# A change to a kernel

A Trainium2 kernel in Tile for eight cores. Each change is traced through the code before it is run; then its result is given, and at the end why.

## The inputs

From the reference program:

~~~python
kernel_name = 'mk_seq_preln_d1_jaxref_r4_e9ffb5'
~~~

The reference program's inputs, by name, type and shape, before any split over the cores:

~~~text
L0_attn_x: bfloat16 [2, 2048, 256]
L0_attn_Wq: bfloat16 [256, 256]
L0_attn_bq: bfloat16 [256]
L0_attn_Wk: bfloat16 [256, 256]
L0_attn_bk: bfloat16 [256]
L0_attn_Wv: bfloat16 [256, 256]
L0_attn_bv: bfloat16 [256]
L0_attn_Wo: bfloat16 [256, 256]
L0_attn_bo: bfloat16 [256]
L0_attn_decay_params: bfloat16 [16, 2]
L0_attn_mix_weights: bfloat16 [16, 2]
L0_ffn_W1: bfloat16 [1024, 256]
L0_ffn_b1: bfloat16 [1024]
L0_ffn_W2: bfloat16 [256, 1024]
L0_ffn_b2: bfloat16 [256]
~~~

## The kernel

This version passes the check below.

~~~python
from concourse import mybir, bass
F = mybir.dt.float32
B = mybir.dt.bfloat16
A = mybir.AluOpType
AF = mybir.ActivationFunctionType
AX = mybir.AxisListType
ET = mybir.EngineType
PSUM = bass.MemoryType.PSUM
SHIFT = 50.0
EPS = 1e-5
def input_shard_spec():
    g = ("core_b", "hbm")
    return {
        "L0_attn_Wq": (g, None), "L0_attn_Wk": (g, None), "L0_attn_Wv": (g, None),
        "L0_attn_bq": (g,), "L0_attn_bk": (g,),
        "L0_attn_decay_params": (g, None), "L0_attn_mix_weights": (g, None),
    }
def kernel(tc, ins, outs):
    nc = tc.nc
    out = outs[0]
    x = ins["L0_attn_x"]
    G = [list(range(8))]
    pools = []
    def pool(**kw):
        p = tc.tile_pool(**kw)
        pools.append(p)
        return p.__enter__()
    cst = pool(name="cst", bufs=1)
    wrk = pool(name="wrk", bufs=2)
    ppool = pool(name="pp", bufs=6)
    spool = pool(name="sps", bufs=2, space=PSUM)
    opool = pool(name="ops", bufs=1, space=PSUM)
    mpool = pool(name="mps", bufs=1, space=PSUM)
    def misc(shape, dt=F, name="m"):
        return mpool.tile(shape, dt, name=name, tag="misc")
    nmm = [0]
    class PE:
        @staticmethod
        def matmul(*a, **k):
            nmm[0] += 1
            return nc.tensor.matmul(*a, **k)
        @staticmethod
        def transpose(*a, **k):
            nmm[0] += 1
            return nc.tensor.transpose(*a, **k)
    pid = nc.sync.partition_id()
    bat = (pid >> 2).with_bounds(min_val=0, max_val=1)
    xb = [cst.tile([128, 4, 256], B, name=f"xb{i}") for i in range(4)]
    xv = x.rearrange("b (n t p) c -> (b n) p t c", n=4, t=4, p=128)
    def load_x(i):
        nc.sync.dma_start(out=xb[i][:], in_=xv[bass.ds(bat * 4 + i, 1)].rearrange("o p t c -> (o p) t c"))
    def vec(name):
        return ins["L0_" + name].rearrange("(o c) -> o c", o=1)
    pf = cst.tile([128, 2, 4, 2], B, name="pf")
    wqkv = cst.tile([64, 3, 256], B, name="wqkv")
    brow = cst.tile([128, 2, 64], B, name="brow")
    load_x(0)
    for k, nm in enumerate(("decay_params", "mix_weights")):
        nc.scalar.dma_start(out=pf[:, k].rearrange("p h n -> p (h n)"),
                            in_=ins["L0_attn_" + nm].rearrange("(o h) n -> o (h n)", o=1).broadcast_to([128, 8]))
    nc.scalar.dma_start(out=wqkv[:, 1, :], in_=ins["L0_attn_Wk"][:, :])
    nc.scalar.dma_start(out=wqkv[:, 0, :], in_=ins["L0_attn_Wq"][:, :])
    nc.scalar.preload_act_table_set("natural_log_exp_and_others")
    nc.gpsimd.dma_start(out=brow[:, 1, :], in_=vec("attn_bk").broadcast_to([128, 64]))
    nc.gpsimd.dma_start(out=brow[:, 0, :], in_=vec("attn_bq").broadcast_to([128, 64]))
    nc.gpsimd.dma_start(out=wqkv[:, 2, :], in_=ins["L0_attn_Wv"][:, :])
    for i in range(1, 4):
        load_x(i)
    wo_ld = cst.tile([128, 2, 256], B, name="wo_ld")
    nc.sync.dma_start(out=wo_ld[:], in_=ins["L0_attn_Wo"].rearrange("(a p) c -> p a c", p=128))
    w1_ld = cst.tile([128, 8, 256], B, name="w1_ld")
    nc.sync.dma_start(out=w1_ld[:], in_=ins["L0_ffn_W1"].rearrange("(a p) c -> p a c", p=128))
    w2_ld = cst.tile([128, 2, 1024], B, name="w2_ld")
    nc.sync.dma_start(out=w2_ld[:], in_=ins["L0_ffn_W2"].rearrange("(a p) c -> p a c", p=128))
    borow = cst.tile([1, 256], B, name="borow")
    bvrow = cst.tile([1, 16, 16], B, name="bvrow")
    b1row = cst.tile([8, 128], B, name="b1row")
    b2row = cst.tile([1, 256], B, name="b2row")
    nc.sync.dma_start(out=borow[:], in_=vec("attn_bo"))
    nc.sync.dma_start(out=bvrow[:].rearrange("p a b -> p (a b)"), in_=vec("attn_bv"))
    nc.sync.dma_start(out=b1row[:], in_=ins["L0_ffn_b1"].rearrange("(k p) -> k p", p=128))
    nc.sync.dma_start(out=b2row[:], in_=vec("ffn_b2"))
    xres = cst.tile([128, 4, 256], B, name="xres")
    for b in range(2):
        nc.sync.dma_start(
            out=xres[64 * b:64 * b + 64],
            in_=x[b].rearrange("(i r t) c -> r t i c", i=4, r=8, t=64)[bass.ds(pid, 1)].rearrange(
                "o t i c -> (o t) i c"))
    ident = cst.tile([128, 128], B, name="ident")
    onesb = cst.tile([128, 512], B, name="onesb")
    epst = cst.tile([128, 1], F, name="epst")
    tio = cst.tile([128, 512], F, name="tio")
    tir = cst.tile([128, 512], F, name="tir")
    dio = cst.tile([128, 128], F, name="dio")
    dab = cst.tile([128, 128], F, name="dab")
    vaug = cst.tile([128, 16, 4, 32], B, name="vaug")
    nc.vector.memset(onesb[:], 1.0)
    nc.vector.memset(epst[:], EPS)
    nc.gpsimd.affine_select(out=ident[:], in_=onesb[:, 0:128], pattern=[[-1, 128]], compare_op=A.is_equal,
                            fill=0.0, base=0, channel_multiplier=1)
    nc.gpsimd.iota(dio[:], pattern=[[1, 128]], base=0, channel_multiplier=-1, allow_small_or_imprecise_dtypes=True)
    nc.gpsimd.iota(tio[:], pattern=[[1, 512]], base=0, channel_multiplier=0, allow_small_or_imprecise_dtypes=True)
    nc.gpsimd.iota(tir[:], pattern=[[-1, 512]], base=512, channel_multiplier=0, allow_small_or_imprecise_dtypes=True)
    nc.vector.memset(vaug[:, :, :, 16:32], 1.0)
    qraw = [cst.tile([128, 512], B, name=f"qraw{i}") for i in range(4)]
    qup = [cst.tile([128, 512], B, name=f"qup{i}") for i in range(4)]
    qdn = [cst.tile([128, 512], B, name=f"qdn{i}") for i in range(4)]
    qdg = [cst.tile([128, 4, 512], B, name=f"qdg{i}") for i in range(4)]
    kraw = [cst.tile([128, 512], B, name=f"kraw{i}") for i in range(4)]
    k1a = [cst.tile([128, 512], B, name=f"k1a{i}") for i in range(4)]
    k1b = [cst.tile([128, 512], B, name=f"k1b{i}") for i in range(4)]
    xnT = [cst.tile([128, 2, 512], B, name=f"xnT{i}") for i in range(4)]
    ka = {}
    kb = {}
    wT = cst.tile([128, 2, 2, 4, 2, 16], B, name="wT")
    wvT = cst.tile([128, 2, 64], B, name="wvT")
    UP = cst.tile([128, 512], B, name="UP")
    DN = cst.tile([128, 512], B, name="DN")
    C = cst.tile([128, 2], F, name="C")
    mask = cst.tile([128, 4, 128], F, name="mask")
    woT = cst.tile([128, 4, 256], B, name="woT")
    w1T = cst.tile([128, 2, 1024], B, name="w1T")
    w2T = cst.tile([128, 8, 256], B, name="w2T")
    xrb = cst.tile([128, 4, 256], F, name="xrb")
    b2b = cst.tile([128, 256], F, name="b2b")
    b1c = cst.tile([128, 8], F, name="b1c")
    lnst = [cst.tile([128, 4, 6], F, name=f"lnst{i}") for i in range(4)]
    lnmv = cst.tile([128, 4, 4, 2], F, name="lnmv")
    lnrs = cst.tile([128, 4, 4], F, name="lnrs")
    xn = [cst.tile([128, 4, 256], B, name=f"xn{i}") for i in range(4)]
    def stats(i):
        for t in range(4):
            nc.vector.bn_stats(lnst[i][:, t, :], xb[i][:, t, :])
        for t in range(4):
            nc.vector.bn_aggr(lnmv[:, i, t, :], lnst[i][:, t, :])
    def rstd(i):
        nc.scalar.activation(lnrs[:, i, :], lnmv[:, i, :, 1], AF.Ln, bias=epst[:])
        nc.scalar.activation(lnrs[:, i, :], lnrs[:, i, :], AF.Exp, scale=-0.5)
    def norm(i):
        for t in range(4):
            nc.vector.tensor_scalar(xn[i][:, t, :], xb[i][:, t, :], lnmv[:, i, t, 0:1], lnrs[:, i, t:t + 1],
                                    A.subtract, A.mult)
    pcol = cst.tile([128, 8], F, name="pcol")
    mix4, qbc, kbc = pcol[:, 4:5], pcol[:, 2:3], pcol[:, 3:4]
    def prep_start():
        V = nc.vector
        pr = cst.tile([128, 2, 4, 2], F, name="pr")
        dpc = cst.tile([128, 4, 2], F, name="dpc")
        mxx = cst.tile([128, 4, 1], F, name="mxx")
        mex = cst.tile([128, 4, 2], F, name="mex")
        eex = cst.tile([128, 4, 2], F, name="eex")
        msum = cst.tile([128, 4, 1], F, name="msum")
        sel8 = cst.tile([128, 8], F, name="sel8")
        sel64 = cst.tile([128, 4, 16], F, name="sel64")
        psel = cst.tile([128, 2, 8], F, name="psel")
        bsel = cst.tile([128, 2, 64], F, name="bsel")
        V.tensor_scalar(dpc[:], pf[:, 0], 0.01, 0.9999, A.max, A.min)
        nc.scalar.activation(pr[:, 0], dpc[:], AF.Ln)
        V.tensor_tensor(mxx[:], pf[:, 1, :, 0:1], pf[:, 1, :, 1:2], A.max)
        V.tensor_tensor(mex[:], pf[:, 1], mxx[:].broadcast_to([128, 4, 2]), A.subtract)
        nc.scalar.activation(eex[:], mex[:], AF.Exp)
        V.tensor_reduce(sel8[:], ident[:].rearrange("p (k d) -> p k d", d=16), AX.X, A.add)
        V.tensor_tensor(msum[:], eex[:, :, 0:1], eex[:, :, 1:2], A.add)
        nc.scalar.activation(msum[:], msum[:], AF.Ln)
        idv = ident[:].rearrange("p (h n d) -> p h n d", h=4, n=2)
        V.tensor_tensor(sel64[:], idv[:, :, 0, :], idv[:, :, 1, :], A.add)
        V.tensor_tensor(pr[:, 1], mex[:], msum[:].broadcast_to([128, 4, 2]), A.subtract)
        prv = pr[:].rearrange("p k h n -> p k (h n)")
        V.tensor_tensor(psel[:], prv, sel8[:].unsqueeze(1).broadcast_to([128, 2, 8]), A.mult)
        V.tensor_reduce(pcol[:, 0:2], psel[:], AX.X, A.add)
        lncol = pcol[:, 0:1]
        nc.scalar.activation(UP[:], tio[:], AF.Exp, scale=lncol)
        V.scalar_tensor_tensor(dab[:], dio[:], -1.0, dio[:], A.mult, A.max)
        stats(0)
        rstd(0)
        nc.scalar.activation(mix4, pcol[:, 1:2], AF.Exp, bias=-1.3862943611198906)
        nc.scalar.activation(DN[:], tir[:], AF.Exp, scale=lncol)
        mk8 = cst.tile([128, 4, 2, 128], F, name="mk8")
        for h in range(2):
            for n in range(2):
                nc.scalar.activation(mk8[:, h, n], dab[:], AF.Exp, scale=pr[:, 0, h, n:n + 1],
                                     bias=pr[:, 1, h, n:n + 1])
        wps = spool.tile([128, 3, 512], F, name="wps", tag="S")
        wpb = wps[:, 0, :].bitcast(B)
        for _ in range(8):
            warm(wps[:, 1, :])
        for i in (1, 0):
            for e in range(2):
                o = (i * 2 + e) * 64
                PE.transpose(wpb[:, o:o + 64], wqkv[:, i, e * 128:e * 128 + 128], ident[0:64, 0:64])
        src = wpb[:, 0:256].rearrange("p (a h d) -> p a h d", a=4, h=4)
        wTv = wT[:].rearrange("p a b h n d -> p (a b) h n d")
        for n in range(2):
            V.tensor_copy(wTv[:, :, :, n, :], src)
        for _ in range(8):
            warm(wps[:, 1, :])
        norm(0)
        ps = spool.tile([128, 3, 512], F, name="ps0", tag="S")
        tp, qp, kp = ps[:, 0, :].bitcast(B), ps[:, 1, :], ps[:, 2, :]
        for t in range(4):
            for e in range(2):
                o = e * 512 + t * 128
                PE.transpose(tp[:, o:o + 128], xn[0][:, t, e * 128:e * 128 + 128], ident[:])
        V.tensor_tensor(bsel[:], brow[:], sel64[:].rearrange("p h d -> p (h d)").unsqueeze(1).broadcast_to(
            [128, 2, 64]), A.mult)
        V.tensor_copy(xnT[0][:, 0, :], tp[:, 0:512])
        nc.scalar.activation(xnT[0][:, 1, :], tp[:, 512:1024], AF.Copy)
        V.tensor_reduce(pcol[:, 2:4], bsel[:], AX.X, A.add)
        for kind, pp in ((1, kp), (0, qp)):
            for e in range(2):
                PE.matmul(pp, lhsT=wT[:, kind, e].rearrange("p h n d -> p (h n d)"),
                                 rhs=xnT[0][:, e, :], start=(e == 0), stop=(e == 1))
        stats(1)
        for h in range(2, 4):
            for n in range(2):
                nc.scalar.activation(mk8[:, h, n], dab[:], AF.Exp, scale=pr[:, 0, h, n:n + 1],
                                     bias=pr[:, 1, h, n:n + 1])
        V.tensor_scalar(kraw[0][:], kp, kbc, mix4, A.add, A.mult)
        nc.scalar.activation(qraw[0][:], qp, AF.Identity, bias=qbc)
        diag_k(0, V)
        for e in range(2):
            o = (4 + e) * 64
            PE.transpose(wpb[:, o:o + 64], wqkv[:, 2, e * 128:e * 128 + 128], ident[0:64, 0:64])
        V.tensor_tensor(mask[:], mk8[:, :, 0, :], mk8[:, :, 1, :], A.add)
        diag_q(0, V)
        V.tensor_copy(wvT[:].rearrange("p a b -> p (a b)"), wpb[:, 256:384])
        rstd(1)
        nc.scalar.activation(C[:, 0:1], lncol, AF.Exp, scale=512.0)
        nc.scalar.activation(C[:, 1:2], lncol, AF.Exp, scale=1024.0)
        norm(1)
    def warm(ps, n=512):
        PE.matmul(ps[:, 0:n], lhsT=onesb[:, 0:128], rhs=onesb[:, 0:n], start=True, stop=True)
    def diag_k(i, eng):
        kv4 = kraw[i][:].rearrange("p (a c) -> p a c", a=4)
        eng.tensor_tensor(k1a[i][:].rearrange("p (a c) -> p a c", a=4), kv4,
                          DN[:, 384:512].unsqueeze(1).broadcast_to([128, 4, 128]), A.mult)
        eng.tensor_tensor(k1b[i][:].rearrange("p (a c) -> p a c", a=4), kv4,
                          UP[:, 0:128].unsqueeze(1).broadcast_to([128, 4, 128]), A.mult)
    def diag_q(i, eng):
        for c in range(4):
            if c < 3:
                eng.tensor_tensor(qdg[i][:, c, 128 * (c + 1):512], qraw[i][:, 128 * (c + 1):512],
                                  UP[:, 0:128 * (3 - c)], A.mult)
            if c > 0:
                eng.tensor_tensor(qdg[i][:, c, 0:128 * c], qraw[i][:, 0:128 * c],
                                  DN[:, 512 - 128 * c:512], A.mult)
    def kver(i, a, m):
        d = ka if a else kb
        if (i, 0) not in d:
            t = cst.tile([128, 512], B, name=f"k{'a' if a else 'b'}{i}_0")
            nc.vector.tensor_tensor(t[:], kraw[i][:], DN[:] if a else UP[:], A.mult)
            d[i, 0] = t
        if (i, m) not in d:
            t = cst.tile([128, 512], B, name=f"k{'a' if a else 'b'}{i}_{m}")
            nc.vector.tensor_scalar(t[:], d[i, 0][:], C[:, m - 1:m], None, A.mult)
            d[i, m] = t
    def vproj(i):
        vp = misc([128, 4, 64], name="vp")
        for t in range(4):
            for e in range(2):
                PE.matmul(vp[:, t, :], lhsT=xnT[i][:, e, t * 128:t * 128 + 128], rhs=wvT[:, e, :],
                                 start=(e == 0), stop=(e == 1))
        return nc.vector.tensor_copy(vaug[:, 4 * i:4 * i + 4, :, 0:16], vp[:].rearrange("p t (h d) -> p t h d", h=4))
    def prep_k(i):
        if i > 1:
            norm(i)
        tp = misc([128, 512], name="tp")[:].bitcast(B)
        for e in range(2):
            for t in range(4):
                o = e * 512 + t * 128
                PE.transpose(tp[:, o:o + 128], xn[i][:, t, e * 128:e * 128 + 128], ident[:])
            if e == 0:
                yield
        nc.vector.tensor_copy(xnT[i][:, 0, :], tp[:, 0:512])
        nc.vector.tensor_copy(xnT[i][:, 1, :], tp[:, 512:1024])
        yield
        pp = misc([128, 512], name="pp")[:]
        for e in range(2):
            PE.matmul(pp, lhsT=wT[:, 1, e].rearrange("p h n d -> p (h n d)"), rhs=xnT[i][:, e, :],
                             start=(e == 0), stop=(e == 1))
            if e == 0:
                yield
        nc.vector.tensor_scalar(kraw[i][:], pp, kbc, mix4, A.add, A.mult)
        kver(i, False, i - 1)
        yield
        late[0] = vproj(i)
        yield
    def prep_q(i):
        pp = misc([128, 512], name="pq")[:]
        for e in range(2):
            PE.matmul(pp, lhsT=wT[:, 0, e].rearrange("p h n d -> p (h n d)"), rhs=xnT[i][:, e, :],
                             start=(e == 0), stop=(e == 1))
            if e == 0:
                yield
        nc.vector.tensor_scalar(qraw[i][:], pp, qbc, None, A.add)
        nc.vector.tensor_tensor(qup[i][:], qraw[i][:], UP[:], A.mult)
        if i < 3:
            nc.vector.tensor_tensor(qdn[i][:], qraw[i][:], DN[:], A.mult)
        diag_k(i, nc.gpsimd)
        diag_q(i, nc.gpsimd)
        for X in range(i):
            kver(X, True, i - X - 1)
        for X in range(i + 1, 4):
            kver(X, False, X - i - 1)
        yield
    quant = {}
    def quantise(nm, w_ld):
        w = w_ld[:].rearrange("p a b -> p (a b)")
        asum = cst.tile([128, 4], F, name="asum" + nm)
        for k in range(4):
            with tc.issue_after(late[0].ins):
                nc.vector.tensor_reduce(asum[:, k:k + 1], w[:, 512 * k:512 * k + 512], AX.X, A.add,
                                        apply_absolute_value=True)
            if k % 2:
                yield
        ahl = cst.tile([128, 2, 4], B, name="ahl" + nm)
        nc.vector.tensor_copy(ahl[:, 0], asum[:])
        nc.vector.tensor_tensor(ahl[:, 1], asum[:], ahl[:, 0], A.subtract)
        yield
        ps = misc([128, 8], name="gps")
        PE.matmul(ps[:], lhsT=onesb[:, 0:128], rhs=ahl[:].rearrange("p a b -> p (a b)"), start=True, stop=True)
        gsum = cst.tile([128, 1], F, name="gsum" + nm)
        nc.vector.tensor_reduce(gsum[:], ps[:], AX.X, A.add)
        thr = cst.tile([128, 2], F, name="thr" + nm)
        nc.vector.tensor_scalar(thr[:, 0:1], gsum[:], 0.5 / 262144.0, 0.5 * EPS, A.mult, A.add)
        nc.vector.tensor_scalar(thr[:, 1:2], thr[:, 0:1], -1.0, None, A.mult)
        neg = wrk.tile([128, 2048], B, name="neg")
        pos = wrk.tile([128, 2048], B, name="pos")
        for k in range(4):
            s = slice(512 * k, 512 * k + 512)
            nc.vector.tensor_scalar(neg[:, s], w[:, s], thr[:, 1:2], None, A.is_lt)
            nc.vector.scalar_tensor_tensor(pos[:, s], w[:, s], thr[:, 0:1], neg[:, s], A.is_gt, A.subtract)
            yield
        quant[nm] = pos
    def prep_wo():
        wop = cst.tile([128, 2, 16, 32], B, name="wop")
        nc.gpsimd.memset(wop[:], 0.0)
        nc.gpsimd.tensor_copy(wop[:, :, :, 0:16], wo_ld[:].rearrange("p a (h d) -> p a h d", h=16))
        bvp = cst.tile([1, 16, 32], B, name="bvp")
        nc.gpsimd.memset(bvp[:], 0.0)
        nc.gpsimd.tensor_copy(bvp[:, :, 0:16], bvrow[:])
        yield
        ps = misc([128, 512], name="wops")[:].bitcast(B)
        for g in range(4):
            for a in range(2):
                o = g * 256 + a * 128
                PE.transpose(ps[:, o:o + 128], wop[:, a, 4 * g:4 * g + 4, :].rearrange("p h d -> p (h d)"),
                                    ident[:])
            if g == 1:
                yield
        nc.vector.tensor_copy(woT[:].rearrange("p a b -> p (a b)"), ps)
        yield
        ps = misc([128, 512], name="bps")[:]
        for g in range(4):
            PE.matmul(ps[:, g:g + 1], lhsT=bvp[:, 4 * g:4 * g + 4, :].rearrange("p h d -> p (h d)"),
                             rhs=onesb[0:1, 0:1], start=True, stop=True)
        PE.matmul(ps[:, 8:16], lhsT=b1row[:], rhs=ident[0:8, 0:8], start=True, stop=True)
        PE.matmul(ps[:, 256:512], lhsT=onesb[0:1, 0:128], rhs=b2row[:], start=True, stop=True)
        bvc = cst.tile([128, 4], B, name="bvc")
        nc.vector.tensor_copy(bvc[:], ps[:, 0:4])
        nc.vector.tensor_copy(b1c[:], ps[:, 8:16])
        nc.vector.tensor_copy(b2b[:], ps[:, 256:512])
        yield
        ps = misc([128, 256], name="bps2")[:]
        PE.matmul(ps, lhsT=onesb[0:1, 0:128], rhs=borow[:], start=True, stop=False)
        for g in range(4):
            PE.matmul(ps, lhsT=bvc[:, g:g + 1].broadcast_to([128, 128]), rhs=woT[:, g, :], start=False,
                             stop=(g == 3))
        bob = cst.tile([128, 256], F, name="bob")
        nc.vector.tensor_copy(bob[:], ps)
        for i in range(4):
            nc.gpsimd.tensor_tensor(xrb[:, i, :], xres[:, i, :], bob[:], A.add)
        yield
    def prep_w1():
        pos = quant["1"]
        for hf in range(2):
            ps = misc([128, 512], name="wtp")[:].bitcast(B)
            for k in range(8):
                PE.transpose(ps[:, k * 128:k * 128 + 128],
                                    pos[:, k * 256 + hf * 128:k * 256 + hf * 128 + 128], ident[:])
                if k == 3:
                    yield
            for k in range(2):
                nc.vector.tensor_copy(w1T[:, hf, 512 * k:512 * k + 512], ps[:, 512 * k:512 * k + 512])
            yield
    def prep_w2():
        pos = quant["2"]
        for hf in range(2):
            ps = misc([128, 512], name="wtp")[:].bitcast(B)
            for k in range(8):
                ft, dh = hf * 4 + k // 2, k % 2
                PE.transpose(ps[:, k * 128:k * 128 + 128],
                                    pos[:, dh * 1024 + ft * 128:dh * 1024 + ft * 128 + 128], ident[:])
                if k == 3:
                    yield
            for k in range(2):
                nc.vector.tensor_copy(w2T[:, hf * 4 + 2 * k:hf * 4 + 2 * k + 2, :].rearrange("p a b -> p (a b)"),
                                      ps[:, 512 * k:512 * k + 512])
            yield
    oT = [cst.tile([128, 16, 32], B, name=f"oT{i}") for i in range(2)]
    for t in oT:
        nc.gpsimd.memset(t[:], 0.0)
    snd = [cst.tile([128, 8, 64], B, name=f"snd{i}") for i in range(4)]
    rcv = [cst.tile([128, 8, 64], B, name=f"rcv{i}") for i in range(4)]
    fin = [cst.tile([128, 256], B, name=f"fin{i}") for i in range(4)]
    gat = [cst.tile([128, 8, 256], B, name=f"gat{i}") for i in range(4)]
    units = [(I, J, h) for I in range(4) for J in range(16) for h in range(4)]
    groups = [units[k:k + 3] for k in range(0, len(units), 3)]
    opsum = {}
    def scores(gi, filled):
        sp = spool.tile([128, 3, 512], F, name="sp", tag="S")
        diag = {}
        if not filled:
            warm(sp[:, 0, :])
        warm(sp[:, 1, :], 256)
        for u, (I, J, h) in enumerate(groups[gi]):
            X, c = J // 4, J % 4
            hs = slice(32 * h, 32 * h + 32)
            cs = slice(128 * c, 128 * c + 128)
            if X < I:
                PE.matmul(sp[:, u, :], lhsT=ka[X, I - X - 1][hs, cs], rhs=qup[I][hs, :], start=True, stop=True)
            elif X > I:
                PE.matmul(sp[:, u, :], lhsT=kb[X, X - I - 1][hs, cs], rhs=qdn[I][hs, :], start=True, stop=True)
            else:
                PE.matmul(sp[:, u, cs], lhsT=kraw[X][hs, cs], rhs=qraw[I][hs, cs], start=True, stop=True)
                if c < 3:
                    PE.matmul(sp[:, u, 128 * (c + 1):512], lhsT=k1a[X][hs, cs],
                                     rhs=qdg[I][hs, c, 128 * (c + 1):512], start=True, stop=True)
                if c > 0:
                    PE.matmul(sp[:, u, 0:128 * c], lhsT=k1b[X][hs, cs],
                                     rhs=qdg[I][hs, c, 0:128 * c], start=True, stop=True)
                diag.setdefault(c, []).append((u, h))
        with tc.high_priority():
            for c, lst in diag.items():
                u0, h0 = lst[0]
                n = len(lst)
                v = sp[:, u0:u0 + n, 128 * c:128 * c + 128]
                nc.vector.tensor_tensor(v, v, mask[:, h0:h0 + n, :], A.mult)
        return sp
    def expo(gi, sp):
        n = len(groups[gi])
        p = ppool.tile([128, 3, 512], B, name="p")
        nc.scalar.activation(p[:, 0:n, :], sp[:, 0:n, :], AF.Exp, bias=-SHIFT)
        return p
    def pv(batch):
        for (I, J, h), p, u in batch:
            if (J, h) == (0, 0):
                opsum[I] = opool.tile([128, 512], F, name="ops")
            PE.matmul(opsum[I][32 * h:32 * h + 32, :], lhsT=vaug[:, J, h, :], rhs=p[:, u, :],
                             start=(J == 0), stop=(J == 15), skip_group_check=True)
            if (J, h) == (15, 3):
                finish_attn(I)
    def finish_attn(I):
        with tc.high_priority():
            t1 = wrk.tile([128, 16, 32], F, name="t1")
            nc.vector.transpose(t1[:].rearrange("p a b -> p (a b)"), opsum[I][:])
            rl = wrk.tile([128, 16], F, name="rl")
            nc.vector.reciprocal(rl[:], t1[:, :, 16])
            nc.vector.tensor_tensor(oT[I % 2][:, :, 0:16], t1[:, :, 0:16],
                                    rl[:].unsqueeze(2).broadcast_to([128, 16, 16]), A.mult)
            nc.vector.transpose(snd[I][:].rearrange("p a b -> p (a b)"),
                                oT[I % 2][:].rearrange("p a b -> p (a b)"))
            inc = cc.remote_dma_broadcast_einops(rcv[I][:], snd[I][:], remote_sem=cc.sems[I],
                                                 rearrange="R p S f -> S p R f")
            cc.wait_inc(cc.sems[I], inc, acquire=[rcv[I][:]])
    def ffn(I):
        last = I == 3
        if last:
            sa = spool.tile([128, 3, 512], F, name="fa", tag="S")
            sb_ = spool.tile([128, 3, 512], F, name="fb", tag="S")
        yp = sa[:, 0, 0:256] if last else misc([128, 256], name="yp")[:]
        for g in range(4):
            for b in range(2):
                pr = slice(64 * b, 64 * b + 64)
                PE.matmul(yp[pr, :], lhsT=rcv[I][:, 4 * b + g, :], rhs=woT[:, g, :], start=(g == 0),
                                 stop=(g == 3), skip_group_check=True)
            if g == 1:
                yield
        x1 = wrk.tile([128, 256], F, name="x1")
        nc.vector.tensor_tensor(x1[:], yp, xrb[:, I, :], A.add)
        st = wrk.tile([128, 6], F, name="st2")
        mv = wrk.tile([128, 2], F, name="mv2")
        rs = wrk.tile([128, 1], F, name="rs2")
        nc.vector.bn_stats(st[:], x1[:])
        nc.vector.bn_aggr(mv[:], st[:])
        x1b = wrk.tile([128, 256], F, name="x1b")
        nc.gpsimd.tensor_tensor(x1b[:], x1[:], b2b[:], A.add)
        yield
        yield
        nc.scalar.activation(rs[:], mv[:, 1:2], AF.Ln, bias=epst[:])
        nc.scalar.activation(rs[:], rs[:], AF.Exp, scale=-0.5)
        z = wrk.tile([128, 256], B, name="z")
        nc.vector.tensor_scalar(z[:], x1[:], mv[:, 0:1], rs[:], A.subtract, A.mult)
        yield
        zp = (sa[:, 1, :] if last else misc([128, 512], name="zp")[:]).bitcast(B)
        for e in range(2):
            PE.transpose(zp[:, e * 128:e * 128 + 128], z[:, e * 128:e * 128 + 128], ident[:])
        zT = wrk.tile([128, 2, 128], B, name="zT")
        nc.vector.tensor_copy(zT[:].rearrange("p a b -> p (a b)"), zp[:, 0:256])
        yield
        hT = wrk.tile([128, 8, 128], B, name="hT")
        for hf in range(2):
            hp = (sa[:, 2, :], sb_[:, 0, :])[hf] if last else misc([128, 512], name="hp")[:]
            for k in range(4):
                ft = hf * 4 + k
                o = hp[:, k * 128:k * 128 + 128]
                for e in range(2):
                    PE.matmul(o, lhsT=w1T[:, e, ft * 128:ft * 128 + 128], rhs=zT[:, e, :], start=(e == 0),
                                     stop=(e == 1))
                if k == 1:
                    yield
            for k in range(4):
                ft = hf * 4 + k
                o = hp[:, k * 128:k * 128 + 128]
                if last and k % 2:
                    nc.scalar.activation(hT[:, ft, :], o, AF.Relu, bias=b1c[:, ft:ft + 1])
                else:
                    nc.vector.tensor_scalar(hT[:, ft, :], o, b1c[:, ft:ft + 1], 0.0, A.add, A.max)
            yield
        o2 = sb_[:, 1, 0:256] if last else misc([128, 256], name="o2")[:]
        for ft in range(8):
            PE.matmul(o2, lhsT=hT[:, ft, :], rhs=w2T[:, ft, :], start=(ft == 0), stop=(ft == 7))
            if ft in (1, 3, 5):
                yield
        nc.vector.tensor_tensor(fin[I][:], o2, x1b[:], A.add)
        inc = cc.remote_dma_broadcast_einops(gat[I][:], fin[I][:], remote_sem=cc.sems[4 + I],
                                             repeat="R p f -> S p R f")
        cc.wait_inc(cc.sems[4 + I], inc, acquire=[gat[I][:]])
        for b in range(2):
            (nc.sync if b == 0 or not last else nc.scalar).dma_start(
                out=out[b, 512 * I:512 * I + 512, :].rearrange("(r t) c -> t r c", r=8),
                in_=gat[I][64 * b:64 * b + 64])
        yield
    with tc.collective(replica_groups=G, shared_outs=[t[:] for t in rcv + gat], sems=8) as cc, \
            tc.manual_schedule(engines={ET.PE, ET.Activation}):
        with tc.manual_schedule(engines={ET.DVE}):
            prep_start()
            stats(2)
            stats(3)
        nc.vector.tensor_tensor(qdn[0][:], qraw[0][:], DN[:], A.mult)
        late = [None]
        fill = []
        def chain():
            vproj(0)
            yield
            for g in ([prep_k(1), prep_k(2), prep_k(3), prep_q(1), prep_wo(), quantise("1", w1_ld), quantise("2", w2_ld),
                       prep_q(2), prep_w1(), prep_w2(), prep_q(3)]):
                yield from g
        bg = chain()
        done = {"bg": False}
        filled = [False]
        def step():
            filled[0] = False
            if not done["bg"]:
                try:
                    n0 = nmm[0]
                    next(bg)
                    filled[0] = nmm[0] > n0
                    return
                except StopIteration:
                    done["bg"] = True
            while ready:
                try:
                    n0 = nmm[0]
                    next(ready[0])
                    filled[0] = nmm[0] > n0
                    return
                except StopIteration:
                    ready.pop(0)
        ready = []
        pvq = []
        waiting = []
        ng = len(groups)
        fin_step = {}
        for gi in range(ng):
            sp = scores(gi, filled[0])
            p = expo(gi, sp)
            if gi == 1:
                rstd(2)
            if gi == 2:
                rstd(3)
            waiting.append((gi, [(u, p, k) for k, u in enumerate(groups[gi])]))
            while waiting and waiting[0][0] <= gi - 2:
                pvq.extend(waiting.pop(0)[1])
            if len(pvq) >= 4:
                b, pvq = pvq[:4], pvq[4:]
                pv(b)
                for (I, J, h), _, _ in b:
                    if (J, h) == (15, 3):
                        fin_step[I] = gi
            for I, s in list(fin_step.items()):
                if gi >= s + 4:
                    ready.append(ffn(I))
                    del fin_step[I]
            step()
            if gi in (1, 3):
                step()
        for _, l in waiting:
            pvq.extend(l)
        while pvq:
            b, pvq = pvq[:4], pvq[4:]
            pv(b)
        for g in ready:
            for _ in g:
                pass
        for _ in ffn(3):
            pass
    for p in reversed(pools):
        p.__exit__(None, None, None)
~~~

## The check

Each version is built for the chip and then run in the instruction-level simulator with its race detector on. The run must end, and the outputs must be finite and agree with the reference within bounds. A version can fail by a data race, a semaphore race, a deadlock, NaN or inf, wrong values, a read of memory that it has not written, or a refusal by the build. The simulator fills memory that was never written with NaN and refuses most reads of bytes that still belong to an earlier tile. Tile gives a tile its slot at its first write; tiles of one tag take their slots in the order in which the code first writes them, while other ready work may be reordered; a deadlock over slots is found when the kernel is built. The race detector takes semaphore waits and drains, with what follows from them, as order. Queue order serves between TensorE's matmuls and transposes, except in the row-tile case below; on another engine it does not order a compute instruction's write after an earlier compute instruction's read, whatever the distance. It also counts as data races, when nothing orders them, two engines on one PSUM bank and 32-partition quadrant, reads included; two matmuls from different row tiles of one tiling mode into one bank and quadrant; and two Pool instructions in which different Q7 cores both read or both write the same 16 partitions, the cores being counted from each operand's start partition. A wait on an engine's compute instruction covers its earlier compute instructions. Most reads of SBUF or PSUM bytes last written under another tensor's name are refused, padding included.

## Change 1, to the kernel above

~~~diff
--- before.py
+++ after.py
@@ -128,18 +128,22 @@
     lnmv = cst.tile([128, 4, 4, 2], F, name="lnmv")
     lnrs = cst.tile([128, 4, 4], F, name="lnrs")
     xn = [cst.tile([128, 4, 256], B, name=f"xn{i}") for i in range(4)]
+    def bn(i, ts):
+        for t in ts:
+            nc.vector.bn_stats(lnst[i][:, t, :], xb[i][:, t, :])
+    def aggr(i, ts):
+        for t in ts:
+            nc.vector.bn_aggr(lnmv[:, i, t, :], lnst[i][:, t, :])
     def stats(i):
-        for t in range(4):
-            nc.vector.bn_stats(lnst[i][:, t, :], xb[i][:, t, :])
-        for t in range(4):
-            nc.vector.bn_aggr(lnmv[:, i, t, :], lnst[i][:, t, :])
-    def rstd(i):
-        nc.scalar.activation(lnrs[:, i, :], lnmv[:, i, :, 1], AF.Ln, bias=epst[:])
-        nc.scalar.activation(lnrs[:, i, :], lnrs[:, i, :], AF.Exp, scale=-0.5)
-    def norm(i):
-        for t in range(4):
-            nc.vector.tensor_scalar(xn[i][:, t, :], xb[i][:, t, :], lnmv[:, i, t, 0:1], lnrs[:, i, t:t + 1],
-                                    A.subtract, A.mult)
+        bn(i, range(4))
+        aggr(i, range(4))
+    def rstd(i, lo=0, hi=4):
+        nc.scalar.activation(lnrs[:, i, lo:hi], lnmv[:, i, lo:hi, 1], AF.Ln, bias=epst[:])
+        nc.scalar.activation(lnrs[:, i, lo:hi], lnrs[:, i, lo:hi], AF.Exp, scale=-0.5)
+    def norm(i, ts=range(4), eng=None):
+        for t in ts:
+            (eng or nc.vector).tensor_scalar(xn[i][:, t, :], xb[i][:, t, :], lnmv[:, i, t, 0:1],
+                                             lnrs[:, i, t:t + 1], A.subtract, A.mult)
     pcol = cst.tile([128, 8], F, name="pcol")
     mix4, qbc, kbc = pcol[:, 4:5], pcol[:, 2:3], pcol[:, 3:4]
     def prep_start():
@@ -171,73 +175,91 @@
         lncol = pcol[:, 0:1]
         nc.scalar.activation(UP[:], tio[:], AF.Exp, scale=lncol)
         V.scalar_tensor_tensor(dab[:], dio[:], -1.0, dio[:], A.mult, A.max)
-        stats(0)
-        rstd(0)
-        nc.scalar.activation(mix4, pcol[:, 1:2], AF.Exp, bias=-1.3862943611198906)
-        nc.scalar.activation(DN[:], tir[:], AF.Exp, scale=lncol)
         mk8 = cst.tile([128, 4, 2, 128], F, name="mk8")
-        for h in range(2):
-            for n in range(2):
-                nc.scalar.activation(mk8[:, h, n], dab[:], AF.Exp, scale=pr[:, 0, h, n:n + 1],
-                                     bias=pr[:, 1, h, n:n + 1])
+        prk = [pr[:, k, 0:3].unsqueeze(3).broadcast_to([128, 3, 2, 128]) for k in range(2)]
+        nc.gpsimd.tensor_tensor(mk8[:, 0:3], dab[:].unsqueeze(1).unsqueeze(1).broadcast_to([128, 3, 2, 128]), prk[0],
+                                A.mult)
+        nc.gpsimd.tensor_tensor(mk8[:, 0:3], mk8[:, 0:3], prk[1], A.add)
+        wm = opool.tile([128, 512], F, name="wm", tag="ops")
         wps = spool.tile([128, 3, 512], F, name="wps", tag="S")
         wpb = wps[:, 0, :].bitcast(B)
         for _ in range(8):
-            warm(wps[:, 1, :])
-        for i in (1, 0):
+            warm(wm)
+        for i in (1, 0, 2):
             for e in range(2):
                 o = (i * 2 + e) * 64
                 PE.transpose(wpb[:, o:o + 64], wqkv[:, i, e * 128:e * 128 + 128], ident[0:64, 0:64])
+        for _ in range(5):
+            warm(wm)
+        bn(0, (0, 1))
+        aggr(0, (0, 1))
+        rstd(0, 0, 2)
+        bn(0, (2, 3))
+        aggr(0, (2, 3))
+        nc.scalar.activation(DN[:], tir[:], AF.Exp, scale=lncol)
+        rstd(0, 2, 4)
+        nc.scalar.activation(mix4, pcol[:, 1:2], AF.Exp, bias=-1.3862943611198906)
         src = wpb[:, 0:256].rearrange("p (a h d) -> p a h d", a=4, h=4)
         wTv = wT[:].rearrange("p a b h n d -> p (a b) h n d")
         for n in range(2):
             V.tensor_copy(wTv[:, :, :, n, :], src)
-        for _ in range(8):
-            warm(wps[:, 1, :])
         norm(0)
         ps = spool.tile([128, 3, 512], F, name="ps0", tag="S")
-        tp, qp, kp = ps[:, 0, :].bitcast(B), ps[:, 1, :], ps[:, 2, :]
+        tp, kp = ps[:, 0, :].bitcast(B), ps[:, 2, :]
+        tq = wps[:, 2, :].bitcast(B)
+        qp = misc([128, 512], name="qp")[:]
         for t in range(4):
-            for e in range(2):
-                o = e * 512 + t * 128
-                PE.transpose(tp[:, o:o + 128], xn[0][:, t, e * 128:e * 128 + 128], ident[:])
+            for e, d in ((0, tp), (1, tq)):
+                PE.transpose(d[:, t * 128:t * 128 + 128], xn[0][:, t, e * 128:e * 128 + 128], ident[:])
         V.tensor_tensor(bsel[:], brow[:], sel64[:].rearrange("p h d -> p (h d)").unsqueeze(1).broadcast_to(
             [128, 2, 64]), A.mult)
         V.tensor_copy(xnT[0][:, 0, :], tp[:, 0:512])
-        nc.scalar.activation(xnT[0][:, 1, :], tp[:, 512:1024], AF.Copy)
+        nc.scalar.activation(xnT[0][:, 1, :], tq[:, 0:512], AF.Copy)
         V.tensor_reduce(pcol[:, 2:4], bsel[:], AX.X, A.add)
+        V.tensor_copy(wvT[:].rearrange("p a b -> p (a b)"), wpb[:, 256:384])
         for kind, pp in ((1, kp), (0, qp)):
             for e in range(2):
                 PE.matmul(pp, lhsT=wT[:, kind, e].rearrange("p h n d -> p (h n d)"),
-                                 rhs=xnT[0][:, e, :], start=(e == 0), stop=(e == 1))
-        stats(1)
-        for h in range(2, 4):
-            for n in range(2):
-                nc.scalar.activation(mk8[:, h, n], dab[:], AF.Exp, scale=pr[:, 0, h, n:n + 1],
-                                     bias=pr[:, 1, h, n:n + 1])
+                          rhs=xnT[0][:, e, :], start=(e == 0), stop=(e == 1))
+        nc.scalar.activation(mk8[:, 0:3], mk8[:, 0:3], AF.Exp)
+        for n in range(2):
+            nc.scalar.activation(mk8[:, 3, n], dab[:], AF.Exp, scale=pr[:, 0, 3, n:n + 1],
+                                 bias=pr[:, 1, 3, n:n + 1])
+        bn(1, (0, 1))
+        V.tensor_tensor(mask[:, 0:3], mk8[:, 0:3, 0, :], mk8[:, 0:3, 1, :], A.add)
         V.tensor_scalar(kraw[0][:], kp, kbc, mix4, A.add, A.mult)
         nc.scalar.activation(qraw[0][:], qp, AF.Identity, bias=qbc)
-        diag_k(0, V)
-        for e in range(2):
-            o = (4 + e) * 64
-            PE.transpose(wpb[:, o:o + 64], wqkv[:, 2, e * 128:e * 128 + 128], ident[0:64, 0:64])
-        V.tensor_tensor(mask[:], mk8[:, :, 0, :], mk8[:, :, 1, :], A.add)
-        diag_q(0, V)
-        V.tensor_copy(wvT[:].rearrange("p a b -> p (a b)"), wpb[:, 256:384])
-        rstd(1)
-        nc.scalar.activation(C[:, 0:1], lncol, AF.Exp, scale=512.0)
-        nc.scalar.activation(C[:, 1:2], lncol, AF.Exp, scale=1024.0)
-        norm(1)
+        diag_k(0, V, (0,))
+        diag_q(0, V, (0,))
+        bn(1, (2, 3))
+        def pre1():
+            aggr(1, range(4))
+            diag_k(0, V, (1,))
+            diag_q(0, V, (1,))
+            V.tensor_tensor(mask[:, 3:4], mk8[:, 3:4, 0, :], mk8[:, 3:4, 1, :], A.add)
+        def pre2():
+            norm(1, (0, 1))
+            norm(1, (2, 3), nc.gpsimd)
+            diag_q(0, V, (2,))
+        def pre3():
+            diag_q(0, V, (3,))
+        def pre4():
+            V.tensor_tensor(qdn[0][:], qraw[0][:], DN[:], A.mult)
+            nc.scalar.activation(C[:, 0:1], lncol, AF.Exp, scale=512.0)
+            nc.scalar.activation(C[:, 1:2], lncol, AF.Exp, scale=1024.0)
+        return {1: pre1, 2: pre2, 3: pre3, 4: pre4}
     def warm(ps, n=512):
         PE.matmul(ps[:, 0:n], lhsT=onesb[:, 0:128], rhs=onesb[:, 0:n], start=True, stop=True)
-    def diag_k(i, eng):
+    def diag_k(i, eng, which=(0, 1)):
         kv4 = kraw[i][:].rearrange("p (a c) -> p a c", a=4)
-        eng.tensor_tensor(k1a[i][:].rearrange("p (a c) -> p a c", a=4), kv4,
-                          DN[:, 384:512].unsqueeze(1).broadcast_to([128, 4, 128]), A.mult)
-        eng.tensor_tensor(k1b[i][:].rearrange("p (a c) -> p a c", a=4), kv4,
-                          UP[:, 0:128].unsqueeze(1).broadcast_to([128, 4, 128]), A.mult)
-    def diag_q(i, eng):
-        for c in range(4):
+        if 0 in which:
+            eng.tensor_tensor(k1a[i][:].rearrange("p (a c) -> p a c", a=4), kv4,
+                              DN[:, 384:512].unsqueeze(1).broadcast_to([128, 4, 128]), A.mult)
+        if 1 in which:
+            eng.tensor_tensor(k1b[i][:].rearrange("p (a c) -> p a c", a=4), kv4,
+                              UP[:, 0:128].unsqueeze(1).broadcast_to([128, 4, 128]), A.mult)
+    def diag_q(i, eng, cs=range(4)):
+        for c in cs:
             if c < 3:
                 eng.tensor_tensor(qdg[i][:, c, 128 * (c + 1):512], qraw[i][:, 128 * (c + 1):512],
                                   UP[:, 0:128 * (3 - c)], A.mult)
@@ -263,7 +285,8 @@
         return nc.vector.tensor_copy(vaug[:, 4 * i:4 * i + 4, :, 0:16], vp[:].rearrange("p t (h d) -> p t h d", h=4))
     def prep_k(i):
         if i > 1:
-            norm(i)
+            norm(i, (0, 1))
+            norm(i, (2, 3), nc.gpsimd)
         tp = misc([128, 512], name="tp")[:].bitcast(B)
         for e in range(2):
             for t in range(4):
@@ -466,9 +489,8 @@
     def ffn(I):
         last = I == 3
         if last:
-            sa = spool.tile([128, 3, 512], F, name="fa", tag="S")
-            sb_ = spool.tile([128, 3, 512], F, name="fb", tag="S")
-        yp = sa[:, 0, 0:256] if last else misc([128, 256], name="yp")[:]
+            tb = [tpool.tile([128, 512], F, name=f"tb{k}") for k in range(6)]
+        yp = tb[0][:, 0:256] if last else misc([128, 256], name="yp")[:]
         for g in range(4):
             for b in range(2):
                 pr = slice(64 * b, 64 * b + 64)
@@ -492,15 +514,15 @@
         z = wrk.tile([128, 256], B, name="z")
         nc.vector.tensor_scalar(z[:], x1[:], mv[:, 0:1], rs[:], A.subtract, A.mult)
         yield
-        zp = (sa[:, 1, :] if last else misc([128, 512], name="zp")[:]).bitcast(B)
+        zp = (tb[1][:] if last else misc([128, 512], name="zp")[:]).bitcast(B)
         for e in range(2):
             PE.transpose(zp[:, e * 128:e * 128 + 128], z[:, e * 128:e * 128 + 128], ident[:])
         zT = wrk.tile([128, 2, 128], B, name="zT")
         nc.vector.tensor_copy(zT[:].rearrange("p a b -> p (a b)"), zp[:, 0:256])
         yield
-        hT = wrk.tile([128, 8, 128], B, name="hT")
+        hTs = [wrk.tile([128, 4, 128], B, name=f"hT{k}") for k in range(2)]
         for hf in range(2):
-            hp = (sa[:, 2, :], sb_[:, 0, :])[hf] if last else misc([128, 512], name="hp")[:]
+            hp = tb[2 + hf][:] if last else misc([128, 512], name="hp")[:]
             for k in range(4):
                 ft = hf * 4 + k
                 o = hp[:, k * 128:k * 128 + 128]
@@ -512,14 +534,14 @@
             for k in range(4):
                 ft = hf * 4 + k
                 o = hp[:, k * 128:k * 128 + 128]
-                if last and k % 2:
-                    nc.scalar.activation(hT[:, ft, :], o, AF.Relu, bias=b1c[:, ft:ft + 1])
+                if last and hf:
+                    nc.scalar.activation(hTs[hf][:, k, :], o, AF.Relu, bias=b1c[:, ft:ft + 1])
                 else:
-                    nc.vector.tensor_scalar(hT[:, ft, :], o, b1c[:, ft:ft + 1], 0.0, A.add, A.max)
+                    nc.vector.tensor_scalar(hTs[hf][:, k, :], o, b1c[:, ft:ft + 1], 0.0, A.add, A.max)
             yield
-        o2 = sb_[:, 1, 0:256] if last else misc([128, 256], name="o2")[:]
+        o2 = tb[4][:, 0:256] if last else misc([128, 256], name="o2")[:]
         for ft in range(8):
-            PE.matmul(o2, lhsT=hT[:, ft, :], rhs=w2T[:, ft, :], start=(ft == 0), stop=(ft == 7))
+            PE.matmul(o2, lhsT=hTs[ft // 4][:, ft % 4, :], rhs=w2T[:, ft, :], start=(ft == 0), stop=(ft == 7))
             if ft in (1, 3, 5):
                 yield
         nc.vector.tensor_tensor(fin[I][:], o2, x1b[:], A.add)
@@ -533,13 +555,10 @@
         yield
     with tc.collective(replica_groups=G, shared_outs=[t[:] for t in rcv + gat], sems=8) as cc, \
             tc.manual_schedule(engines={ET.PE, ET.Activation}):
-        with tc.manual_schedule(engines={ET.DVE}):
-            prep_start()
-            stats(2)
-            stats(3)
-        nc.vector.tensor_tensor(qdn[0][:], qraw[0][:], DN[:], A.mult)
+        dv = tc.manual_schedule(engines={ET.DVE})
+        dv.__enter__()
+        pre = prep_start()
         late = [None]
-        fill = []
         def chain():
             vproj(0)
             yield
@@ -573,12 +592,19 @@
         ng = len(groups)
         fin_step = {}
         for gi in range(ng):
+            if gi in pre:
+                pre[gi]()
+            if gi == 4:
+                dv.__exit__(None, None, None)
+                stats(2)
+                rstd(2)
+            if gi == 8:
+                stats(3)
+                rstd(3)
             sp = scores(gi, filled[0])
             p = expo(gi, sp)
-            if gi == 1:
-                rstd(2)
-            if gi == 2:
-                rstd(3)
+            if gi == 0:
+                rstd(1)
             waiting.append((gi, [(u, p, k) for k, u in enumerate(groups[gi])]))
             while waiting and waiting[0][0] <= gi - 2:
                 pvq.extend(waiting.pop(0)[1])
@@ -593,7 +619,7 @@
                     ready.append(ffn(I))
                     del fin_step[I]
             step()
-            if gi in (1, 3):
+            if gi in (2, 3):
                 step()
         for _, l in waiting:
             pvq.extend(l)
@@ -603,6 +629,9 @@
         for g in ready:
             for _ in g:
                 pass
+        for _ in range(3):
+            pools.pop().__exit__(None, None, None)
+        tpool = pool(name="tps", bufs=1, space=PSUM)
         for _ in ffn(3):
             pass
     for p in reversed(pools):
~~~

### Trace

1. The diff, hunk by hunk.
 - `stats` splits into `bn(i, ts)` and `aggr(i, ts)`. `rstd` takes a column range and `norm` takes a subset of `t` and an engine. Buffers: `lnst`, `lnmv`, `lnrs`, `xn`.
 - `prep_start`: the first three heads of `mk8` get their affine part on Pool, then one Exp. The warm matmuls move to `wm` (tag "ops", one bank). The Wv transposes move earlier. The second half of the x transposes goes to `tq = wps[:, 2, :]`, and `qp` moves to the misc bank. The end of the preparation becomes `pre1` to `pre4`, returned as `{1: pre1, 2: pre2, 3: pre3, 4: pre4}`.
 - `diag_k` and `diag_q` take subsets. `prep_k` for i > 1 puts half of its norm on Pool.
 - `ffn`: the last call uses `tb` tiles from a new `tpool`, and `hT` becomes two tiles.
 - Main loop: the DVE manual schedule runs until gi = 4. `pre[gi]()` runs at the top of a trip, `rstd(1)` moves to gi 0, `stats`/`rstd` of 2 and 3 move to gi 4 and 8, and the double steps become gi 2 and 3.
 - Tail: three PSUM pools are closed and `tpool` is opened.

2. Pool's 4-dim `tensor_tensor` on `mk8[:, 0:3]`. The shapes are [128,3,2,128] for the output, for `dab` with two zero steps, and for `pr[:, k, 0:3]` with a zero step. Beyond the partitions each has three dims. The Trainium skill (DVE scalar operands) gives tensor_tensor three 3-D patterns, and the SBUF page carries the partition count apart from the step/count pairs, so three free dims fit. All operands are in SBUF and start at partition 0, so each Q7 core keeps its own 16 partitions. The arithmetic exp(dab·ln d + ln mix) is the old scale-and-bias form.

3. PSUM in `prep_start`. `wps` bank 0 holds the transposes, bank 2 holds `tq`. `ps` bank 0 holds `tp` and bank 2 holds `kp`; `qp` has the misc bank. Does PE write a bank under a reader? The Wv transposes now precede the copies of `src` and `wvT`, and nothing writes `wps` bank 0 after them. `wm` is written by PE only; `opsum[0]` shares its name-derived tag, so the total stays 6 + 1 + 1 = 8 banks. Closed by `for i in (1, 0, 2):` standing before both copies.

4. Scores against the deferred work.
 - Group 0 is (0,0,0..2): it reads `mask[:, 0:3]`, `k1a[0]` and `qdg[0][:, 0]`, all written in `prep_start`.
 - Group 1 holds h = 3 at c = 0 and two units at c = 1. `pre1` at the top of gi 1 writes mask 3, `k1b` and c = 1.
 - Group 2 first meets c = 2 (`pre2`), group 4 first meets c = 3 (`pre3`, at gi 3), and group 5 first meets `qdn[0]` (`pre4`, at gi 4).
 Each is written before its use in `scores`.

5. Now the other readers: who writes `lnmv[:, 1]` before `rstd(1)`? The read is `nc.scalar.activation(lnrs[:, i, lo:hi], lnmv[:, i, lo:hi, 1], AF.Ln, ...)`, called under `if gi == 0: rstd(1)`. `prep_start` calls `bn(1, (0, 1))` and `bn(1, (2, 3))`, which write only `lnst[1]`. The sole aggregation for block 1 is `aggr(1, range(4))` inside `pre1`, whose key is 1.
 At gi = 0 the test `if gi in pre:` is false. So the code issues scores(0), expo(0), rstd(1), and only in the next trip `aggr(1)`. The Ln therefore reads columns of `lnmv` that no instruction has yet written. A dependency tracker built from access history makes the later write wait for this read, not the other way round.

6. Does anything recompute it? `lnrs[:, 1]` is written only by `rstd(1)`, and the call at gi 0 is the only one. `pre2`'s `norm(1, ...)` would then use the reciprocal deviation taken from unwritten bytes. With NaN fill, the Ln and the following Exp are NaN on every schedule, because Activation is in manual order.

7. `xn[1]` by the same method. The steps are: gi 0 runs one `next(bg)`, which does `vproj(0)` and yields. gi 1 runs one step, which enters `prep_k(1)`; with `i > 1` false it issues four `PE.transpose(tp[...], xn[1][:, t, 0:128], ident[:])` and yields. `norm(1, (0, 1))` and `norm(1, (2, 3), nc.gpsimd)` are in `pre2`, at the top of gi 2. So the transposes precede every write of `xn[1]`, a tile that has had no first write at all. The old code called `norm(1)` inside `prep_start`, before the loop, after `stats(1)` and `rstd(1)`. Both reads have lost their writer by exactly one trip.

8. Rest of the background schedule. By the end of gi 3 six steps have run after `vproj(0)` is counted as one: two transpose steps, two matmul steps with `kver(1, False, 0)`, then `vproj(1)`. Group 5's `kb[1, 0]` exists by then. `stats(2)` and `rstd(2)` stand at gi 4 before that trip's `prep_k(2)` step. For block 3, `prep_k(2)` has five yields, so its steps cover gi 4 to 8, and `prep_k(3)` starts at gi 9, after `stats(3)` and `rstd(3)` at gi 8. Those blocks are in order; only block 1 is not.

9. Tail. `pools.pop()` three times closes misc, ops and sps, in reverse order of opening; `tpool` with six one-bank tags needs at most 6 of 8 banks. `pvq` and the `ready` generators are drained before. `hTs` halves index as `ft // 4`, `ft % 4`, matching the writes. No further fault appears there.

10. Weighing. Steps 5 and 7 are certain on every schedule: block 1's `lnmv` is read at gi 0 before `aggr(1)`, and `xn[1]` is read at gi 1 before `norm(1)`. The natural first failure is a read of never-written memory, whether caught at a tile with no slot or at the fill. A report as NaN is the nearest alternative, and a refusal by the build for the slotless tile comes after that. The forecast is a failure by an unwritten read.

Verdict before the run: it reads memory that it has not written, or goes out of bounds (chance of passing: 3 in 100).

### Result

The version read memory that it had not written, or went out of bounds.

~~~text
concourse.bass_interp.WorkerFailure: Worker process crashed during simulation: 1 (exit code 1), 2 (exit code 1), 3 (exit code 1), 4 (exit code 1), 5 (exit code 1), 6 (exit code 1), 7 (exit code 1), 8 (exit code 1)
Worker 1 raised RuntimeError: Attempt to read data for sbuf tensor lnmv_213 (id: 75) accessed memory that's uninitialized
(The other workers' errors are in this exception's `raised`, and on stderr.)
~~~

## Trying a fix

Steps 5 and 7 found this fault. The message's `lnmv_213` is step 5's `lnmv`, read by `rstd(1)` at gi 0 ahead of `aggr(1, range(4))` in `pre1`. Step 7's transposes of `xn[1]` at gi 1 need the same mending, as their `norm(1, ...)` calls stand in `pre2`.

~~~diff
--- before.py
+++ after.py
@@ -233,12 +233,12 @@
         diag_q(0, V, (0,))
         bn(1, (2, 3))
+        aggr(1, range(4))
         def pre1():
-            aggr(1, range(4))
             diag_k(0, V, (1,))
             diag_q(0, V, (1,))
             V.tensor_tensor(mask[:, 3:4], mk8[:, 3:4, 0, :], mk8[:, 3:4, 1, :], A.add)
-        def pre2():
             norm(1, (0, 1))
             norm(1, (2, 3), nc.gpsimd)
+        def pre2():
             diag_q(0, V, (2,))
         def pre3():
~~~

The aggregation now ends `prep_start`, before `rstd(1)` at gi 0, and both halves of `norm(1)` follow at the top of gi 1, before the step that transposes `xn[1]`. No tile, bank or step is added, and `kb[1, 0]` still exists by group 5. Every deferred mask and diagonal product keeps its place before its group. What remains is a fault hidden behind the first, in the new PSUM tail or the out-of-block manual schedule; the code shows none. Chance of passing: 88 in 100.

The patched version passed the check.

The run confirms the new order in the simulator; the patched version was not run on a chip. The patch cures the fault. It gives up deferring `aggr(1, range(4))` to trip 1, and puts `norm(1, ...)` a trip earlier, so its DVE half precedes group 1's mask multiply in manual order. Calling `rstd(1)` in `pre1`, between the aggregation and the norms, is another place to mend. No run tested the norm hunk alone.

## Why change 1 failed

The deciding rule is write-before-read in code order: Tile builds its dependencies from the accesses already issued, so a write issued after a read waits for it and cannot supply its data. The original kernel was protected by `stats(1)`, `rstd(1)` and `norm(1)` in that order inside `prep_start`. A chip would be harmed too (not run): the Ln would take leftover SBUF bytes, and the early transposes would take leftover `xn[1]`, corrupting block 1's keys, queries and values.

The trace in hindsight. The forecast was right, by the right cause; step 5 decided it. Recounted, step 8 holds: six `step()` calls by the end of trip 3 (1, 1, 2, 2) cover `vproj(0)` and the five yields of `prep_k(1)`; `prep_k(2)` covers trips 4 to 8, and `prep_k(3)` starts at trip 9. Step 6 gives the wrong reason for "on every schedule": Activation's manual order does not place the DVE's `aggr(1)`, and what holds is step 5's dependency, which makes that later write wait for the Ln. The first result settles step 10's doubt between a refused read and NaN: the read was refused. Step 7's second fault was not reported by that run; the patched version does not have it, since its norms precede the `step()` of trip 1. No step rested on left-out lines.

To carry over. When preparation work is deferred into numbered trips of an unrolled loop, list for each moved write the trip of every reader, including readers elsewhere in the loop body and in background generators, and check that the write is issued first.
